# A change to a kernel

A Trainium2 kernel in raw Bass. Each change is traced through the code before it is run; then its result is given, and at the end why.

## The inputs

From the reference program:

~~~python
kernel_name = 'mk_macaron_d1_jaxref_r8_e076c8'
~~~

The reference program's inputs, by name, type and shape:

~~~text
L0_attn_hidden_states: float32 [8, 256, 256]
L0_attn_Wq: float32 [256, 192]
L0_attn_Wk: float32 [256, 192]
L0_attn_Wv: float32 [256, 384]
L0_attn_Wa: float32 [256, 6]
L0_attn_Wb: float32 [256, 6]
L0_attn_Wg: float32 [256, 384]
L0_attn_Wo: float32 [384, 256]
L0_attn_conv_wq: float32 [192, 4]
L0_attn_conv_wk: float32 [192, 4]
L0_attn_conv_wv: float32 [384, 4]
L0_attn_A_log: float32 [6]
L0_attn_dt_bias: float32 [6]
L0_attn_norm_weight: float32 [64]
L0_ffn_gate_w: float32 [8, 256]
L0_ffn_w1: float32 [8, 256, 176]
L0_ffn_w2: float32 [8, 176, 256]
L0_ffn_w3: float32 [8, 256, 176]
L0_ffn_sw1: float32 [256, 176]
L0_ffn_sw2: float32 [176, 256]
L0_ffn_sw3: float32 [256, 176]
~~~

## The kernel

This version passes the check below. Parts that the changes do not touch are left out, as marked.

~~~python
from contextlib import ExitStack
import concourse.bass as bass
from concourse import mybir
ALU = mybir.AluOpType
ACT = mybir.ActivationFunctionType
# ... lines 6 to 12 stand in the diff
NQ = P // CH
NG = B // NQ
NC = T // CH
NT = NG * NC
KD = D // P
NP = NT // 2
TOK = NT * P
E, HID = 8, 176
HT = (E * HID + HID + P - 1) // P
HF = HT * P
CHUNK = 512
NCHUNK = TOK // CHUNK
TPC = CHUNK // P
H, DK, DV = 6, 32, 64
QK, VD = H * DK, H * DV
FEAT = 2 * QK + VD
FM = FEAT // P
GAB = VD + 2 * H
KO = VD // P
INST = NT * H
IH = INST // 32
TAPS = 4
PAD = TAPS - 1
EARLY = 2
# ... lines 37 to 48 stand in the diff
    same = p[:, None] // CH == p[None, :] // CH
    c[:, C_ID:C_ID + P] = np.eye(P)
    c[:, C_TRI:C_TRI + P] = same & (p[:, None] <= p[None, :])
    c[:, C_STR:C_STR + P] = same & (p[:, None] > p[None, :])
    c[:, C_BLK:C_BLK + P] = same
    t = np.arange(CH)
    c[:, C_INC:C_INC + CH] = (p % CH)[:, None] <= t[None, :]
# ... lines 56 to 64 stand in the diff
    ctx = ExitStack()
# ... lines 66 to 73 stand in the diff
        return nc.alloc_sbuf_tensor_at(name, shape, dt, offset=base + off)
    def sem(name):
        return ctx.enter_context(nc.semaphore(name))
    KB = 1024
    xres = at("xres", 0, [P, NT, D])
# ... lines 79 to 88 stand in the diff
    o += 4 * NT * 2
    vareps = at("vareps", o, [P, NT])
    o += 4 * NT
    stdev = at("stdev", o, [P, NT])
    o += 4 * NT
# ... lines 94 to 97 left out
    o += 16 * D
    F = (o + 63) // 64 * 64
    triu = ident[:, C_TRI:C_TRI + P]
    strict = ident[:, C_STR:C_STR + P]
    blocks = ident[:, C_BLK:C_BLK + P]
# ... lines 103 to 108 stand in the diff
    ffn = []
    for f in range(2):
        t = {}
        for n, name in enumerate(["w1h", "w1l", "w3h", "w3l"]):
            t[name] = at(f"{name}_{f}", F + n * WB, [P, KD, HF], F32R)
        for n, name in enumerate(["w2h", "w2l"]):
            t[name] = at(f"{name}_{f}", F + (4 + n) * WB, [P, HT, D], F32R)
        r = F + 6 * WB
        early = r if f == 0 else 16 * KB
        t["r1"] = at(f"r1_{f}", early, [P, KD, HF])
        t["r3"] = at(f"r3_{f}", early + WB, [P, KD, HF])
        t["r2"] = at(f"r2_{f}", r + 2 * WB, [P, HT, D])
        C4 = 4 * CHUNK
        t["s"] = at(f"s_{f}", r, [P, 2, CHUNK])
        t["p"] = at(f"p_{f}", r + 2 * C4, [P, 2, CHUNK])
        t["a"] = at(f"a_{f}", r + 4 * C4, [P, 2, CHUNK])
# ... lines 125 to 142 stand in the diff
            t[name] = at(f"{name}_{f}", r, [P, NT])
# ... lines 144 to 151 stand in the diff
    wgab_r = at("wgab_r", FEND + 4 * KD * FEAT, [P, KD, GAB])
    o = FEND + 4 * KD * FEAT + 4 * KD * GAB
    wo_r = at("wo_r", o, [P, KO, D])
    AEND = o + 4 * KO * D
    woh = at("woh", F, [P, KO, D], F32R)
# ... lines 157 to 163 left out
    wqkvh = at("wqkvh", o, [P, KD, FEAT], F32R)
    wqkvl = at("wqkvl", o + 4 * KD * FEAT, [P, KD, FEAT], F32R)
    o += 8 * KD * FEAT
    wgabh = at("wgabh", o, [P, KD, GAB], F32R)
# ... lines 168 to 202 left out
    ol = at("ol", TL + 4 * SB, [P, NG, KO, P], F32R)
    R = at("R", XN, [P, NG, VD])
    rhsd = at("rhsd", TL, [P, INST, CH])
    ltn = at("ltn", TL, [P, INST, CH])
    sqs = [at("sq0", XN, [P, NT // 2, P]), at("sq1", TL + 4 * TOK, [P, NT // 2, P])]
    ysums = [ysum0, at("ysum1", TL, [P, B, T])] * (FM // 2)
    ysums[FM - 1] = at("ysum5", 40 * KB, [P, B, T])
    o = TL + 5 * SB
    assert o >= AEND and o >= TL + SL
# ... lines 212 to 214 left out
    o += 64
    nwt = at("nwt", o, [P, 1])
    kq = at("kq", 16 * KB, [P, 2, NT, QK])
    X = at("X", 16 * KB, [P, IH, CH, CH])
# ... lines 219 to 236 stand in the diff
        pe.matmul(dst, ll, rh, start=start, stop=False, **kw)
        pe.matmul(dst, lh, rl, start=False, stop=False, **kw)
        return pe.matmul(dst, lh, rh, start=False, stop=stop, **kw)
# ... lines 240 to 251 stand in the diff
            for key, w, sw, sm in (("r1", w1, sw1, "rw1"), ("r3", w3, sw3, "rw3")):
                for k in range(KD):
                    sp.dma_start(t[key][:, k, 0:RT].rearrange("p (e h) -> p e h", e=E),
                                 w[:, k * P:(k + 1) * P, :].rearrange("e p h -> p e h")).then_inc(s[sm], 16)
                    sp.dma_start(t[key][:, k, RT:RT + HID], sw[k * P:(k + 1) * P, :]).then_inc(s[sm], 16)
        def load_gate(f):
            for k in range(KD):
                sp.dma_start(ffn[f]["gr"][:, k, :], gate_w[k * P:(k + 1) * P, :]).then_inc(s["rgate"], 16)
        def load_down(f):
            t = ffn[f]
            n = RT // P
            sp.dma_start(t["r2"][:, 0:n, :],
                         w2.rearrange("e h d -> (e h) d").rearrange("(n p) d -> p n d", p=P)).then_inc(s["rw2"], 16)
# ... lines 265 to 271 stand in the diff
            r = slice(k * P, (k + 1) * P)
            sp.dma_start(wqkv_r[:, k, 0:QK], wq[r, :]).then_inc(s["rattn"], 16)
            sp.dma_start(wqkv_r[:, k, QK:2 * QK], wk[r, :]).then_inc(s["rattn"], 16)
            sp.dma_start(wqkv_r[:, k, 2 * QK:FEAT], wv[r, :]).then_inc(s["rattn"], 16)
            sp.dma_start(wgab_r[:, k, 0:VD], wg[r, :]).then_inc(s["rattn"], 16)
            sp.dma_start(wgab_r[:, k, VD:VD + H], wa[r, :]).then_inc(s["rattn"], 16)
            sp.dma_start(wgab_r[:, k, VD + H:GAB], wb[r, :]).then_inc(s["rattn"], 16)
        sp.dma_start(wo_r[:, :, :], wo.rearrange("(k p) d -> p k d", p=P)).then_inc(s["rattn"], 16)
        row = 0
        for w, rows in ((cwq, QK), (cwk, QK), (cwv, VD)):
            done = 0
            while done < rows:
                m, p0 = divmod(row, P)
                n = min(P - p0, rows - done)
                sp.dma_start(cw[p0:p0 + n, m, :], w[done:done + n, :]).then_inc(s["small_in"], 16)
                done += n
                row += n
        sp.dma_start(alog[:, :], a_log).then_inc(s["small_in"], 16)
# ... lines 290 to 295 stand in the diff
            for q in range(NQ):
                sp.dma_start(tri_out[q, n].rearrange("n s t -> s n t"),
                             ltn[CH * q:CH * q + CH, n, :]).then_inc(s["tri_w"], 16)
        sp.wait_ge(s["tri_w"], 16 * NQ * NG)
        sp.dma_start(X[:, :, :, :].rearrange("p h s t -> p (h s t)"),
                     tri_out.rearrange("q (n h) s t -> (q n) (h s t)", h=IH)).then_inc(s["tri_r"], 16)
        sp.wait_ge(s["inv_ok"], 2)
        sp.dma_start(inv_in.rearrange("q (n h) s t -> (q n) (h s t)", h=IH),
                     U[:, :, :, :].rearrange("p h s t -> p (h s t)")).then_inc(s["inv_w"], 16)
        sp.wait_ge(s["inv_w"], 16)
        for sm, c in (("inv_a", slice(0, EARLY)), ("inv_r", slice(EARLY, NC))):
            for g in range(NG):
                n = slice((g * NC + c.start) * H, (g * NC + c.stop) * H)
                for q in range(NQ):
                    sp.dma_start(tt[CH * q:CH * q + CH, n, :],
                                 inv_in[q, n].rearrange("n s t -> s n t")).then_inc(s[sm], 16)
        load_up(1)
        sp.wait_ge(s["o_ok"], NC)
# ... lines 314 to 333 stand in the diff
                for k in range(KD):
# ... lines 335 to 365 stand in the diff
            with pe.Fori(0, NCHUNK) as i:
                c = bass.ds(i * CHUNK, CHUNK)
                steps = HT * NCHUNK * f + i * HT
                def down(j):
                    pe.wait_ge(s["alo_ok"], steps + j + 2)
                    if j == 0:
                        pe.wait_ge(s["res_ok"], 1 + i + NCHUNK * f)
                    for q in range(TPC):
                        dst = ps[:, 6 + q // 2, (q % 2) * D:(q % 2 + 1) * D]
                        tok = slice(q * P, (q + 1) * P)
                        mm = acc3(pe, dst, t["ahi"][:, j % 3, tok], t["alo"][:, j % 3, tok],
                                  t["w2h"][:, j, :], t["w2l"][:, j, :],
                                  j == 0 and q % 2 == 0, j == HT - 1, skip_group_check=True)
                    mm.then_inc(s["ystep"], 1)
                for j in range(HT):
                    hid = slice(j * P, (j + 1) * P)
                    pe.wait_ge(s["silu_ok"], 1 + steps + max(j - 1, 0))
                    for k in range(KD):
                        mm = acc3(pe, ps[:, j % 2, :], t["w1h"][:, k, hid], t["w1l"][:, k, hid],
                                  xhi[:, k, c], xlo[:, k, c], k == 0, k == KD - 1)
# ... lines 386 to 395 stand in the diff
                down(HT - 1)
        def project():
            pe.wait_ge(s["xlo_ok"], 2 * NP)
            pe.wait_ge(s["attn_lo"], 2)
# ... lines 400 to 406 left out
            def features(m):
                for ch in range(NCHUNK):
                    n = bank()
                    c = slice(ch * CHUNK, (ch + 1) * CHUNK)
                    f = slice(m * P, (m + 1) * P)
                    for k in range(KD):
                        mm = acc3(pe, ps[:, n, :], wqkvh[:, k, f], wqkvl[:, k, f], xhi[:, k, c], xlo[:, k, c],
                                  k == 0, k == KD - 1)
                    mm.then_inc(s["pj_ok"], 1)
            def gate_tiles(r):
                for i in range(4 * r, 4 * r + 4):
                    n = bank()
                    c = slice(i * P, (i + 1) * P)
                    for k in range(KD):
                        mm = acc3(pe, ps[:, n, 0:GAB], xhi[:, k, c], xlo[:, k, c], wgabh[:, k, :], wgabl[:, k, :],
                                  k == 0, k == KD - 1)
                    mm.then_inc(s["pj_ok"], 1)
            def turn(m):
                pe.wait_ge(s["conv_ok"], m + 1)
                for r in range(4):
                    if m > 0:
                        pe.wait_ge(s["tq_ev"], 4 * (m - 1) + r + 1)
                    for i in range(4):
                        g, c = divmod(4 * r + i, NC)
                        mm = pe.transpose(ps[:, 4 + r, i * P:(i + 1) * P],
# ... lines 432 to 445 left out
        def decays():
# ... lines 447 to 449 left out
            for r, m in enumerate((triu, strict, blocks)):
                mm = pe.matmul(ps[:, 0, r * INST:(r + 1) * INST], m, gall, start=True, stop=True)
# ... lines 452 to 461 left out
        def grams(turn):
# ... lines 463 to 466 left out
            for i in range(INST):
# ... lines 468 to 476 left out
                for q in range(NQ):
                    r = slice(CH * q, CH * q + CH)
                    mm = pe.matmul(ps[r, bank, (i % 8) * 2 * CH:(i % 8 + 1) * 2 * CH], kT[r, n, f], kq[r, :, n, f],
# ... lines 480 to 482 left out
        def chunk_steps():
# ... lines 484 to 494 left out
            def predict(c):
                pe.wait_ge(s["S_ok"], c)
                for g, h, r, v in each():
                    mm = pe.matmul(ps[r, g, v], kT[r, g * NC + c, h * DK:(h + 1) * DK], S[r, c % 2, g, v],
                                   start=True, stop=True)
                mm.then_inc(s["r_ok"], 1)
            def within(c):
                for g, h, r, v in each():
                    mm = pe.matmul(ps[r, 4 + g, v], dec[r, (g * NC + c) * H + h, :], dlt[r, g, v],
                                   start=(c == 0 and h == 0), stop=True, skip_group_check=True)
                mm.then_inc(s["o_ok"], 1)
            def turn(c):
                pe.wait_ge(s["on_ok"], c + 1)
                for g in range(NG):
                    if c > 0:
                        pe.wait_ge(s["wo_ev"], NG * (c - 1) + g + 1)
                    for k in range(KO):
                        mm = pe.transpose(ps[:, 6 + g, k * P:(k + 1) * P],
# ... lines 513 to 515 left out
            def deltas(c):
# ... lines 517 to 519 left out
                for g, h, r, v in each():
                    mm = pe.matmul(ps[r, 2 + g, v], tt[r, (g * NC + c) * H + h, :], R[r, g, v],
# ... lines 522 to 528 left out
            def update(c):
                for g, h, r, v in each():
                    mm = pe.matmul(ps[r, g, v], qkv[r, g * NC + c, QK + h * DK:QK + (h + 1) * DK],
                                   dlt[r, g, v], start=True, stop=True)
                mm.then_inc(s["su_ok"], 1)
            def project_out(c):
                for g in range(NG):
                    pe.wait_ge(s["ol_ok"], NG * c + g + 1)
                    for k in range(KO):
                        mm = acc3(pe, ps[:, 6 + g, 0:D], oh[:, g, k, :], ol[:, g, k, :],
# ... lines 539 to 558 left out
        pe.sem_inc(s["ystep"], 1)
# ... lines 560 to 565 left out
        feed_forward(1)
    @block.scalar
    def _(act):
        def layernorm(ph):
# ... lines 570 to 604 stand in the diff
                    act.wait_ge(s["a_ok"], steps + j + 2)
                    act.wait_ge(s["ystep"], 1 + steps + max(j - 2, 0))
                    act.copy(t["ahi"][:, j % 3, :], t["a"][:, j % 2, :]).then_inc(s["ahi_ok"], 1)
                for j in range(HT):
                    act.wait_ge(s["h_ok"], steps + j + 1)
                    act.wait_ge(s["p_ok"], 1 + steps + max(j - 1, 0))
                    act.activation(t["s"][:, j % 2, :], ps[:, j % 2, :], ACT.Silu).then_inc(s["silu_ok"], 1)
                    if j >= 1:
                        high(j - 1)
                high(HT - 1)
        def project():
            act.wait_ge(s["rattn"], 16 * 13)
            act.wait_ge(s["res_ok"], 1 + NCHUNK)
            act.copy(wqkvh[:, :, :], wqkv_r[:, :, :]).then_inc(s["attn_hi"], 1)
            act.copy(wgabh[:, :, :], wgab_r[:, :, :]).then_inc(s["attn_hi"], 1)
            act.wait_ge(s["wo_sc"], 1)
            act.copy(woh[:, :, :], wo_r[:, :, :]).then_inc(s["wo_sc"], 1)
        def convolve():
            act.wait_ge(s["small_in"], 16 * 11)
# ... lines 624 to 631 left out
            def features(m):
                for ch in range(NCHUNK):
                    n = job[0]
                    job[0] += 1
                    g, half = divmod(ch, 2)
# ... lines 637 to 694 left out
        def chunk_steps():
# ... lines 696 to 702 left out
            def high(c):
                for g in range(NG):
                    act.wait_ge(s["ot_ok"], NG * c + g + 1)
                    if c > 0:
                        act.wait_ge(s["wo_ok"], NG * (c - 1) + g + 1)
                    act.copy(oh[:, g, :, :].rearrange("p k t -> p (k t)"),
                             ps[:, 6 + g, 0:KO * P]).then_inc(s["oh_ok"], 1)
            def deltas(c):
                act.wait_ge(s["d_ok"], c + 1)
                act.copy(dlt[:, :, :], ps[:, 2:4, 0:VD]).then_inc(s["dlt_ok"], 1)
            def deviation(c):
                cs = slice(c * NG * H, (c + 1) * NG * H)
# ... lines 715 to 722 left out
                if c < NC:
                    deltas(c)
                if 0 < c <= NC:
                    deviation(c - 1)
# ... lines 727 to 742 stand in the diff
        def split_weights(f):
            t = ffn[f]
            RT = (E + 1) * HID
            for raw in ("r1", "r3"):
                pool.memset(t[raw][:, :, RT:HF], 0.0).then_inc(s["padz"], 1)
# ... lines 748 to 770 stand in the diff
                    pool.wait_ge(s["ahi_ok"], steps + j + 1)
                    pool.tensor_tensor(t["alo"][:, j % 3, :], t["a"][:, j % 2, :],
                                       t["ahi"][:, j % 3, :].bitcast(F32), ALU.subtract).then_inc(s["alo_ok"], 1)
        def attention():
            pool.wait_ge(s["res_ok"], 1 + NCHUNK)
            pool.memset(cb[:, :, :, 0:PAD], 0.0).then_inc(s["cbz"], 1)
            pool.wait_ge(s["attn_hi"], 2)
            pool.tensor_tensor(wqkvl[:, :, :], wqkv_r[:, :, :], wqkvh[:, :, :].bitcast(F32),
                               ALU.subtract).then_inc(s["attn_lo"], 1)
            pool.tensor_tensor(wgabl[:, :, :], wgab_r[:, :, :], wgabh[:, :, :].bitcast(F32),
                               ALU.subtract).then_inc(s["attn_lo"], 1)
            pool.wait_ge(s["wo_sc"], 2)
            pool.tensor_tensor(wol[:, :, :], wo_r[:, :, :], woh[:, :, :].bitcast(F32),
                               ALU.subtract).then_inc(s["wo_sc"], 1)
# ... lines 785 to 788 left out
            pool.tensor_tensor(rhsd[:, :, :], gall.unsqueeze(2).broadcast_to((P, INST, CH)),
                               incl.unsqueeze(1).broadcast_to((P, INST, CH)), ALU.mult).then_inc(s["rhsd_ok"], 1)
            pool.wait_ge(s["cum_ok"], 1 + INST * CH // 512)
            pool.wait_ge(s["dec_ok"], INST * CH // 512)
            pool.tensor_tensor(ltn[:, :, :], dec[:, :, :], nstrict.unsqueeze(1).broadcast_to((P, INST, CH)),
                               ALU.mult).then_inc(s["mask_ok"], 1)
            pool.wait_ge(s["mask_ok"], 1)
            pool.tensor_tensor(dec[:, :, :], dec[:, :, :], incl.unsqueeze(1).broadcast_to((P, INST, CH)),
                               ALU.mult).then_inc(s["mask_ok"], 1)
# ... lines 798 to 812 left out
        def first_rows():
# ... lines 814 to 816 left out
            for c in range(CH - 1):
                rows, cols = min(c + 1, POOL_ROWS), CH - 1 - c
                tmp = tmpP[:, :, 0:rows * cols].rearrange("p h (j i) -> p h j i", j=rows)
                pool.tensor_tensor(tmp, X[:, :, c:c + 1, c + 1:CH].broadcast_to((P, IH, rows, cols)),
                                   U[:, :, 0:rows, c:c + 1].broadcast_to((P, IH, rows, cols)),
                                   ALU.mult).then_inc(s["row_ok"], 1)
# ... lines 823 to 831 left out
        pool.sem_inc(s["alo_ok"], 1)
# ... lines 833 to 836 left out
        pool.wait_ge(s["inv_w"], 16)
# ... lines 838 to 840 left out
    def _(v):
        chain = [0]
        def link(ins):
            chain[0] += 1
            ins.then_inc(s["dch"], 1)
# ... lines 846 to 862 stand in the diff
                if n >= 4:
                    v.wait_ge(s["tr_ok"], NT * ph + n - 3)
                v.tensor_scalar(xn[:, n % 4, :], xres[:, n, :], moments[:, n, 0:1], rstd[:, n:n + 1],
                                ALU.subtract, ALU.mult).then_inc(s["xn_ok"], 1)
            for n in range(4):
                normal(n)
            for m in range(NP):
                v.wait_ge(s["xhi_ok"], NP * ph + m + 1)
                c = slice(m * 2 * P, (m + 1) * 2 * P)
                v.tensor_tensor(xlo[:, :, c], ps[:, m % 4, :].rearrange("p (k t) -> p k t", k=KD),
                                xhi[:, :, c].bitcast(F32), ALU.subtract).then_inc(s["xlo_ok"], 1)
                for n in (2 * m + 4, 2 * m + 5):
                    if n < NT:
# ... lines 876 to 944 stand in the diff
                v.wait_ge(s["tap_ok"], m + 1)
                v.wait_ge(s["cbz"], 1)
                for i in range(1, PAD):
                    link(v.scalar_tensor_tensor(out=ysums[m][:, :, :], in0=cb[:, m % 2, :, i:i + T],
                                                scalar=cw[:, m, i:i + 1], in1=ysums[m][:, :, :],
                                                op0=ALU.mult, op1=ALU.add))
            def last_tap(m):
                if m > 0:
                    v.wait_ge(s["tq_ok"], 4 * m)
                for b in range(B):
                    g, q = divmod(b, NQ)
# ... lines 956 to 961 left out
            def square_sums(m):
                per = P // DK
                for r in range(2):
                    v.wait_ge(s["sq_ok"], 2 * m + r + 1)
                    v.tensor_reduce(ss_qk[:, r * NT // 2:(r + 1) * NT // 2, m * per:(m + 1) * per],
                                    sqs[r][:, :, :].rearrange("p n (h d) -> p n h d", d=DK), AX_X,
                                    ALU.add).then_inc(s["l2_ss"], 1)
            def softplus_in():
                v.wait_ge(s["pj_ev"], (FM - 1) * NCHUNK + NT)
# ... lines 971 to 991 left out
                link(v.scalar_tensor_tensor(out=m_["sp"][:, :, :], in0=m_["z"][:, :, :], scalar=0.0,
                                            in1=m_["lnw"][:, :, :], op0=ALU.max, op1=ALU.add))
# ... lines 994 to 1016 left out
            for r in range(2):
                half = slice(r * NT // 2, (r + 1) * NT // 2)
# ... lines 1019 to 1037 left out
        def triangles():
# ... lines 1039 to 1048 left out
            for c in range(POOL_ROWS, CH - 1):
                rows, cols = c + 1 - POOL_ROWS, CH - 1 - c
                tmp = tmpU[:, :, 0:rows * cols].rearrange("p h (j i) -> p h j i", j=rows)
                mine = slice(POOL_ROWS, c + 1)
# ... lines 1053 to 1059 left out
        def chunk_steps():
# ... lines 1061 to 1063 left out
            def residues(c):
# ... lines 1065 to 1073 left out
                if c < NC - 1:
                    gt = ge[:, 2, :].rearrange("p (n h) -> p n h", h=H)[:, c:NT:NC, :].unsqueeze(3).broadcast_to(
# ... lines 1076 to 1078 left out
            def low(c):
                for g in range(NG):
                    v.wait_ge(s["oh_ok"], NG * c + g + 1)
                    v.tensor_tensor(ol[:, g, :, :].rearrange("p k t -> p (k t)"), ps[:, 6 + g, 0:KO * P],
                                    oh[:, g, :, :].rearrange("p k t -> p (k t)").bitcast(F32),
                                    ALU.subtract).then_inc(s["ol_ok"], 1)
            def mean_square(c):
# ... lines 1086 to 1092 left out
                v.tensor_scalar(rms, rms, 1.0 / DV, EPS, ALU.mult, ALU.add).then_inc(s["ost_ok"], 1)
            def state(c):
# ... lines 1095 to 1097 left out
                else:
                    v.tensor_tensor(S[:, (c + 1) % 2, :, :], tmpS[:, :, :], ps[:, 0:2, 0:VD], ALU.add).then_inc(s["S_ok"], 1)
            def normalize(c):
                ov = qkv[:, c:NT:NC, 2 * QK:FEAT]
                ov4 = ov.rearrange(heads, h=H)
                std = small["ostd"][:, :, :].rearrange(flat)[:, c * NG * H:(c + 1) * NG * H]
                v.wait_ge(s["osd_ok"], c + 1)
                link(v.reciprocal(std, std))
                r4 = std.rearrange("p (g h) -> p g h", g=NG).unsqueeze(3).broadcast_to((P, NG, H, DV))
                link(v.tensor_tensor(ov4, ov4, r4, ALU.mult))
                v.tensor_tensor(ov, ov, silug[:, c:NT:NC, :], ALU.mult).then_inc(s["on_ok"], 1)
            def residual(c):
                for g in range(NG):
# ... lines 1111 to 1119 stand in the diff
                    mean_square(c - 1)
                if c < NC - 1:
                    state(c)
                if 0 < c <= NC:
# ... lines 1124 to 1130 stand in the diff
        feed_forward(0)
        v.wait_ge(s["res_ok"], 1 + NCHUNK)
        v.wait_ge(s["small_in"], 16 * 11)
        v.wait_ge(s["rattn"], 16 * 13)
        v.tensor_scalar(wo_r[:, :, :], wo_r[:, :, :], nwt[:, 0:1], None, ALU.mult).then_inc(s["wo_sc"], 1)
# ... lines 1136 to 1145 left out
def kernel(**inputs):
# ... lines 1147 to 1152 left out
    for name in [f"L0_attn_{n}" for n in _INS] + [f"L0_ffn_{n}" for n in _FFN] + ["constants"]:
# ... lines 1154 to 1162 left out
        args.append(nc.dram_tensor(f"in_{name}_dram", a.shape, _mybir.dt.from_np(a.dtype), kind="ExternalInput").ap())
    args.append(nc.dram_tensor("out_0_dram", (B, T, D), _mybir.dt.float32, kind="ExternalOutput").ap())
# ... lines 1165 to 1167 left out
~~~

## The check

Each version is built for the chip and then run in the instruction-level simulator with its race detector on. The run must end, and the outputs must be finite and agree with the reference within bounds. A version can fail by a data race, a semaphore race, a deadlock, NaN or inf, wrong values, a read of memory that it has not written, or a refusal by the build. The simulator fills memory that was never written with NaN and refuses most reads of bytes that still belong to an earlier tile. The race detector takes semaphore waits and drains, with what follows from them, as order. Queue order serves between TensorE's matmuls and transposes, except in the row-tile case below; on another engine it does not order a compute instruction's write after an earlier compute instruction's read, whatever the distance. It also counts as data races, when nothing orders them, two engines on one PSUM bank and 32-partition quadrant, reads included; two matmuls from different row tiles of one tiling mode into one bank and quadrant; and two Pool instructions in which different Q7 cores both read or both write the same 16 partitions, the cores being counted from each operand's start partition. A wait on an engine's compute instruction covers its earlier compute instructions. Most reads of SBUF or PSUM bytes last written under another tensor's name are refused, padding included.

## Change 1, to the kernel above

~~~diff
--- before.py
+++ after.py
@@ -6,7 +6,6 @@
 AX_X = mybir.AxisListType.X
 F32 = mybir.dt.float32
 F32R = mybir.dt.float32r
-BF16 = mybir.dt.bfloat16
 P = 128
 B, T, D = 8, 256, 256
 CH = 32
@@ -37,12 +36,26 @@
 POOL_ROWS = 3
 ROUTE = E + 1
 EPS = 1e-5
+RING = 4
+assert (HT - 1) % RING == 0
+def slot(j):
+    return j % RING if j < HT - 1 else RING
+def pieces(j):
+    out, p = [], 0
+    while p < P:
+        e = min((j * P + p) // HID, E)
+        q = P if e == E else min(P, (e + 1) * HID - j * P)
+        out.append((p, q, e))
+        p = q
+    return out
+def arrived(j, upto=None):
+    return 16 * sum(len(pieces(m)) for m in range(HT if upto is None else upto + 1) if slot(m) == slot(j))
 C_ID, C_TRI, C_STR, C_BLK = 0, P, 2 * P, 3 * P
 C_INC = 4 * P
 C_NST = C_INC + CH
 C_TIE = C_NST + CH
-C_SEL = C_TIE + E * E
-C_ALL = C_SEL + HF
+C_THR = C_TIE + E * E
+C_ALL = C_THR + E
 def constants(np):
     c = np.zeros((P, C_ALL), np.float32)
     p = np.arange(P)
@@ -56,9 +69,7 @@
     c[:, C_NST:C_NST + CH] = -1.0 * ((p % CH)[:, None] < t[None, :])
     e = np.arange(E)
     c[:, C_TIE:C_TIE + E * E] = (e[None, :] < e[:, None]).reshape(1, E * E)
-    j = np.arange(HF)
-    for r in range(3 * ROUTE):
-        c[r, C_SEL:C_SEL + HF] = (j // HID == r % ROUTE) & (j < (E + 1) * HID)
+    c[:, C_THR:C_THR + E] = e + 0.5 - (E - 2)
     return c
 def macaron(nc, x, wq, wk, wv, wg, wa, wb, wo, cwq, cwk, cwv, a_log, dt_bias, nw, gate_w,
             w1, w2, w3, sw1, sw2, sw3, consts, out):
@@ -66,8 +77,7 @@
     base = (nc.sbuf_base + 63) // 64 * 64
     room = nc.sbuf_usable_end - base
     def at(name, off, shape, dt=F32):
-        size = 2 if dt == BF16 else 4
-        n = size
+        n = 4
         for s in shape[1:]:
             n *= s
         assert off + n <= room, (name, off + n, room)
@@ -79,10 +89,8 @@
     xhi = at("xhi", 16 * KB, [P, KD, TOK], F32R)
     xlo = at("xlo", 32 * KB, [P, KD, TOK], F32R)
     o = 48 * KB
-    ident = at("ident", o, [P, 4 * P + 2 * CH + E * E])
-    o += 4 * (4 * P + 2 * CH + E * E)
-    identb = at("identb", o, [P, P], BF16)
-    o += 2 * P
+    ident = at("ident", o, [P, C_ALL])
+    o += 4 * C_ALL
     stats = at("stats", o, [P, NT, 6])
     o += 4 * NT * 6
     moments = at("moments", o, [P, NT, 2])
@@ -103,6 +111,7 @@
     incl = ident[:, C_INC:C_INC + CH]
     nstrict = ident[:, C_NST:C_NST + CH]
     tie = ident[:, C_TIE:C_TIE + E * E]
+    places = ident[:, C_THR:C_THR + E]
     WB = 4 * KD * HF
     W2B = 4 * HT * D
     assert WB == W2B
@@ -125,18 +134,16 @@
         t["ahi"] = at(f"ahi_{f}", r + 6 * C4, [P, 3, CHUNK], F32R)
         t["alo"] = at(f"alo_{f}", r + 9 * C4, [P, 3, CHUNK], F32R)
         r += 3 * WB
-        t["sel"] = at(f"sel_{f}", r, [P, HF], BF16)
-        r += 2 * HF
-        t["cT"] = at(f"cT_{f}", r, [P, TOK], BF16)
-        r += 2 * TOK
+        t["cring"] = at(f"cring_{f}", r, [P, RING + 1, CHUNK])
+        r += 4 * (RING + 1) * CHUNK
         t["sT"] = at(f"sT_{f}", r, [P, TOK])
         t["gt"] = at(f"gt_{f}", r, [P, NT, E, E])
-        t["eq"] = at(f"eq_{f}", r + 4 * NT * E * E, [P, NT, E, E])
+        t["cT"] = at(f"cT_{f}", r, [P, TOK])
         r += 4 * TOK
         for name in ["gr", "gh", "gl"]:
             t[name] = at(f"{name}_{f}", r, [P, KD, E], F32 if name == "gr" else F32R)
             r += 4 * KD * E
-        for name in ["sc", "rank", "ss"]:
+        for name in ["sc", "rank", "less", "ss"]:
             t[name] = at(f"{name}_{f}", r, [P, NT, E])
             r += 4 * NT * E
         for name in ["cs", "cr"]:
@@ -144,8 +151,6 @@
             r += 4 * NT
         t["c9"] = at(f"c9_{f}", r, [P, NT, ROUTE])
         r += 4 * NT * ROUTE
-        t["c3"] = at(f"c3_{f}", r, [P, NT, 3 * ROUTE], BF16)
-        r += 2 * NT * 3 * ROUTE
         ffn.append(t)
     FEND = (r + 63) // 64 * 64
     wqkv_r = at("wqkv_r", FEND, [P, KD, FEAT])
@@ -219,18 +224,19 @@
     U = at("U", 16 * KB + SL, [P, IH, CH, CH])
     S = at("S", 42 * KB, [P, 2, NG, VD])
     ps = ctx.enter_context(nc.psum_tensor("ps", [P, 8, 512], F32))
+    comb = [nc.dram_tensor(f"comb_{f}", [ROUTE, TOK], F32, kind="Internal").ap() for f in range(2)]
     tri_out = nc.dram_tensor("tri_out", [NQ, INST, CH, CH], F32, kind="Internal").ap()
     inv_in = nc.dram_tensor("inv_in", [NQ, INST, CH, CH], F32, kind="Internal").ap()
-    names = ("x_in const_in rw1 rw3 rw2 rgate rattn small_in x_out tri_w tri_r inv_w inv_a inv_r "
-             "const_ok w1h_ok w3h_ok w2h_ok w1l_ok w3l_ok w2l_ok wgt_hi wgt_lo attn_hi attn_lo wo_sc "
-             "ln_var ln_sd xn_ok tr_ok xhi_ok xlo_ok "
-             "sc_ok sig_ok scT_ok c3_ok c3T_ok cT_ok "
-             "h_ok uc_ok silu_ok p_ok a_ok ahi_ok alo_ok ystep y_ok res_ok "
+    names = ("x_in0 x_in1 const_in rw1 rw3 rw2 rgate rattn small_in x_out tri_w tri_r inv_w inv_a inv_r "
+             "w1h_ok w3h_ok w2h_ok w1l_ok w3l_ok w2l_ok wgt_hi wgt_lo attn_hi attn_lo wo_sc "
+             "st_ok ln_var ln_sd xn_ok tr_ok xhi_ok xlo_ok "
+             "sc_ok sig_ok scT_ok c9_ok c9T_ok cTa_ok cTb_ok comb_w "
+             "h_ok u_ok silu_ok p_ok a_ok ahi_ok alo_ok ystep y_ok res_ok "
              "padz cbz pj_ok pj_ev tap_ok conv_ok sq_ok tq_ok tq_ev dch "
              "l2_ss l2_sd z_ok ez_ok w_ok lnw_ok g_ok cum_ok ge_ok rhsd_ok dec_ok beta_ok kb_ok qk_ok "
              "kT_ok qT_ok mask_ok gm_ok gm_ev gm_n scaled_ok u_init row_ok inv_ok "
              "r_ok R_ok d_ok dlt_ok o_ok o_ev su_ok S_ok ost_ok osd_ok on_ok ot_ok oh_ok ol_ok wo_ok wo_ev kE_ok").split()
-    s = {n: sem(n) for n in names}
+    s = {n: sem(n) for n in names + [f"cr{r}" for r in range(RING + 1)]}
     def gview(r):
         return r.rearrange("p (c b t) -> p c b t", c=TPC, b=NQ)
     def acc3(pe, dst, lh, ll, rh, rl, start, stop, **kw):
@@ -240,12 +246,6 @@
     block = ctx.enter_context(nc.Block())
     @block.sync
     def _(sp):
-        for b in range(B):
-            g, q = divmod(b, NQ)
-            sp.dma_start(xres[CH * q:CH * q + CH, g * NC:(g + 1) * NC, :],
-                         x[b].rearrange("(c t) d -> t c d", t=CH)).then_inc(s["x_in"], 16)
-        sp.dma_start(ident[:, :], consts[:, 0:C_SEL]).then_inc(s["const_in"], 16)
-        sp.dma_start(ffn[0]["sT"][:, 0:HF], consts[:, C_SEL:C_ALL]).then_inc(s["const_in"], 16)
         RT = E * HID
         def load_up(f):
             t = ffn[f]
@@ -265,7 +265,37 @@
             sp.dma_start(t["r2"][:, n, :], sw2[0:P, :]).then_inc(s["rw2"], 16)
             sp.wait_ge(s["padz"], 3 * (f + 1))
             sp.dma_start(t["r2"][0:HID - P, n + 1, :], sw2[P:HID, :]).then_inc(s["rw2"], 16)
+        sp.dma_start(ident[:, :], consts[:, :]).then_inc(s["const_in"], 16)
+        def expert_weights(f):
+            t = ffn[f]
+            def tile(i, j):
+                for p0, p1, e in pieces(j):
+                    sp.dma_start(t["cring"][p0:p1, slot(j), :],
+                                 comb[f][e:e + 1, bass.ds(i * CHUNK, CHUNK)].broadcast_to((p1 - p0, CHUNK))
+                                 ).then_inc(s[f"cr{slot(j)}"], 16)
+            for r in range(2):
+                half = slice(r * TOK // 2, (r + 1) * TOK // 2)
+                sp.wait_ge(s[("cTa_ok", "cTb_ok")[r]], f + 1)
+                sp.dma_start(comb[f][:, half], t["cT"][0:ROUTE, half]).then_inc(s["comb_w"], 16)
+            sp.wait_ge(s["comb_w"], 32 * (f + 1))
+            first = list(range(RING)) + [HT - 1]
+            for j in first:
+                tile(0, j)
+            with sp.Fori(0, NCHUNK - 1) as i:
+                for j in range(HT):
+                    sp.wait_ge(s["a_ok"], HT * NCHUNK * f + i * HT + j + 2)
+                    if j < HT - 1 - RING:
+                        tile(i, j + RING)
+                    else:
+                        tile(i + 1, slot(j) if j < HT - 1 else j)
+            for j in range(HT - 1 - RING):
+                sp.wait_ge(s["a_ok"], HT * (NCHUNK * (f + 1) - 1) + j + 2)
+                tile(NCHUNK - 1, j + RING)
         load_gate(0)
+        for b in range(B):
+            g, q = divmod(b, NQ)
+            sp.dma_start(xres[CH * q:CH * q + CH, g * NC:(g + 1) * NC, :],
+                         x[b].rearrange("(c t) d -> t c d", t=CH)).then_inc(s[f"x_in{g}"], 16)
         load_up(0)
         load_down(0)
         for k in range(KD):
@@ -290,6 +320,7 @@
         sp.dma_start(dtb[:, :], dt_bias).then_inc(s["small_in"], 16)
         for r in range(P // DV):
             sp.dma_start(nwt[r * DV:(r + 1) * DV, :], nw).then_inc(s["small_in"], 16)
+        expert_weights(0)
         for g in range(NG):
             n = slice(g * INST // NG, (g + 1) * INST // NG)
             sp.wait_ge(s["gm_ev"], (g + 1) * INST // 8 // NG)
@@ -314,20 +345,35 @@
         load_down(1)
         sp.wait_ge(s["wo_ev"], NT)
         load_gate(1)
-        sp.dma_start(ffn[1]["sT"][:, 0:HF], consts[:, C_SEL:C_ALL]).then_inc(s["const_in"], 16)
-        sp.wait_ge(s["res_ok"], 1 + 2 * NCHUNK)
-        for b in range(B):
-            g, q = divmod(b, NQ)
-            sp.dma_start(out[b].rearrange("(c t) d -> t c d", t=CH),
-                         xres[CH * q:CH * q + CH, g * NC:(g + 1) * NC, :]).then_inc(s["x_out"], 16)
-        sp.wait_ge(s["x_out"], 16 * B)
+        expert_weights(1)
+        for i in range(NCHUNK):
+            sp.wait_ge(s["res_ok"], 1 + NCHUNK + i + 1)
+            g, half = divmod(i, NCHUNK // NG)
+            for q in range(NQ):
+                tok = slice(half * TPC * CH, (half + 1) * TPC * CH)
+                sp.dma_start(out[g * NQ + q, tok].rearrange("(c t) d -> t c d", t=CH),
+                             xres[CH * q:CH * q + CH, i * TPC:(i + 1) * TPC, :]).then_inc(s["x_out"], 16)
+        sp.wait_ge(s["x_out"], 16 * NQ * NCHUNK)
     @block.tensor
     def _(pe):
         def layernorm(ph):
             if ph == 0:
-                pe.wait_ge(s["const_in"], 32)
+                pe.wait_ge(s["const_in"], 16)
+            f, route = divmod(ph, 2)
+            def scores(i):
+                t = ffn[f]
+                if i == 0:
+                    pe.wait_ge(s["wgt_lo"], f + 1)
+                pe.wait_ge(s["xlo_ok"], NP * ph + (i + 1) * TPC // 2)
+                for k in range(KD):
+                    c = slice(i * CHUNK, (i + 1) * CHUNK)
+                    mm = acc3(pe, ps[0:E, 4 + i, :], t["gh"][:, k, :], t["gl"][:, k, :], xhi[:, k, c], xlo[:, k, c],
+                              k == 0, k == KD - 1)
+                mm.then_inc(s["sc_ok"], 1)
             for n in range(NT):
                 m = n // 2
+                if route == 0 and n in (6, 10, 14):
+                    scores((n - 6) // 4)
                 pe.wait_ge(s["xn_ok"], NT * ph + n + 1)
                 if n % 2 == 0 and m >= 4:
                     pe.wait_ge(s["xlo_ok"], NP * ph + m - 3)
@@ -335,31 +381,25 @@
                     mm = pe.transpose(ps[:, m % 4, k * 2 * P + (n % 2) * P:k * 2 * P + (n % 2) * P + P],
                                       xn[:, n % 4, k * P:(k + 1) * P], ident[:, C_ID:C_ID + P])
                 mm.then_inc(s["tr_ok"], 1)
+            if route == 0:
+                scores(NCHUNK - 1)
         def route(f):
             t = ffn[f]
-            ph = 2 * f
-            pe.wait_ge(s["xlo_ok"], NP * (ph + 1))
-            pe.wait_ge(s["wgt_lo"], f + 1)
-            for i in range(NCHUNK):
-                for k in range(KD):
-                    c = slice(i * CHUNK, (i + 1) * CHUNK)
-                    mm = acc3(pe, ps[0:E, i, :], t["gh"][:, k, :], t["gl"][:, k, :], xhi[:, k, c], xlo[:, k, c],
-                              k == 0, k == KD - 1)
-                mm.then_inc(s["sc_ok"], 1)
             pe.wait_ge(s["sig_ok"], NCHUNK * (f + 1))
             for n in range(NT):
-                mm = pe.transpose(ps[:, 4, n * E:(n + 1) * E], t["sT"][0:E, n * P:(n + 1) * P],
+                mm = pe.transpose(ps[:, 0, n * E:(n + 1) * E], t["sT"][0:E, n * P:(n + 1) * P],
                                   ident[0:E, C_ID:C_ID + E])
             mm.then_inc(s["scT_ok"], 1)
-            pe.wait_ge(s["c3_ok"], f + 1)
-            half = NT // 2
+            pe.wait_ge(s["c9_ok"], f + 1)
             for n in range(NT):
-                v = ps[0:3 * ROUTE, 5 + n // half, :].bitcast(BF16)
-                mm = pe.transpose(v[:, (n % half) * P:(n % half + 1) * P], t["c3"][:, n, :], identb[:, :])
-            mm.then_inc(s["c3T_ok"], 1)
-            pe.wait_ge(s["cT_ok"], 2 * (f + 1))
-            for w in "132":
-                pe.wait_ge(s[f"w{w}l_ok"], f + 1)
+                mm = pe.transpose(ps[0:ROUTE, 4 + n // TPC, (n % TPC) * P:(n % TPC + 1) * P], t["c9"][:, n, :],
+                                  ident[:, C_ID:C_ID + P])
+                if n % (NT // 2) == NT // 2 - 1:
+                    mm.then_inc(s["c9T_ok"], 1)
+            pe.wait_ge(s["cTa_ok"], f + 1)
+            pe.wait_ge(s["cTb_ok"], f + 1)
+            for w, n in (("1", KD), ("3", 1), ("2", 1)):
+                pe.wait_ge(s[f"w{w}l_ok"], n * (f + 1))
         def feed_forward(f):
             t = ffn[f]
             route(f)
@@ -386,10 +426,9 @@
                     mm.then_inc(s["h_ok"], 1)
                     pe.wait_ge(s["a_ok"], 1 + steps + max(j - 1, 0))
                     for k in range(KD):
-                        acc3(pe, ps[:, 2 + j % 2, :], t["w3h"][:, k, hid], t["w3l"][:, k, hid],
-                             xhi[:, k, c], xlo[:, k, c], k == 0, k == KD - 1)
-                    pe.matmul(ps[:, 4 + j % 2, :], t["sel"][0:3 * ROUTE, hid], t["cT"][0:3 * ROUTE, c],
-                              start=True, stop=True).then_inc(s["uc_ok"], 1)
+                        mm = acc3(pe, ps[:, 2 + j % 2, :], t["w3h"][:, k, hid], t["w3l"][:, k, hid],
+                                  xhi[:, k, c], xlo[:, k, c], k == 0, k == KD - 1)
+                    mm.then_inc(s["u_ok"], 1)
                     if j >= 2:
                         down(j - 2)
                 down(HT - 2)
@@ -570,35 +609,43 @@
             act.wait_ge(s["ln_var"], ph + 1)
             act.activation(stdev[:, :], vareps[:, :], ACT.Sqrt).then_inc(s["ln_sd"], 1)
             if ph == 2:
-                act.wait_ge(s["w1l_ok"], 2)
+                high_part(1, "2")
+                act.wait_ge(s["w1l_ok"], 2 * KD)
                 act.wait_ge(s["w3l_ok"], 2)
             for m in range(NP):
+                if ph == 0 and m in (NP - 3, NP - 2):
+                    high_part(0, "1", m - (NP - 3))
                 act.wait_ge(s["tr_ok"], NT * ph + 2 * m + 2)
                 act.copy(xhi[:, :, m * 2 * P:(m + 1) * 2 * P],
                          ps[:, m % 4, :].rearrange("p (k t) -> p k t", k=KD)).then_inc(s["xhi_ok"], 1)
-        def high_part(f, w):
+                if ph != 1 and m in (3, 5, 7):
+                    sigmoid(ph // 2, (m - 3) // 2)
+            if ph != 1:
+                sigmoid(ph // 2, NCHUNK - 1)
+        def sigmoid(f, i):
+            act.wait_ge(s["sc_ok"], NCHUNK * f + i + 1)
+            act.activation(ffn[f]["sT"][0:E, i * CHUNK:(i + 1) * CHUNK], ps[0:E, 4 + i, :],
+                           ACT.Sigmoid).then_inc(s["sig_ok"], 1)
+        def high_part(f, w, k=None):
             t = ffn[f]
             if f == 1:
                 act.wait_ge(s["wo_ev"], NT)
             act.wait_ge(s["padz"], 3 * (f + 1))
             act.wait_ge(s["rw" + w], (48 if w == "2" else 64) * (f + 1))
-            act.copy(t[f"w{w}h"][:, :, :], t["r" + w][:, :, :]).then_inc(s[f"w{w}h_ok"], 1)
+            part = slice(None) if k is None else slice(k, k + 1)
+            act.copy(t[f"w{w}h"][:, part, :], t["r" + w][:, part, :]).then_inc(s[f"w{w}h_ok"], 1)
         def high_gate(f):
             t = ffn[f]
             act.wait_ge(s["rgate"], 32 * (f + 1))
             act.copy(t["gh"][:, :, :], t["gr"][:, :, :]).then_inc(s["wgt_hi"], 1)
         def feed_forward(f):
             t = ffn[f]
-            for i in range(NCHUNK):
-                act.wait_ge(s["sc_ok"], NCHUNK * f + i + 1)
-                if i == 0:
-                    act.wait_ge(s["const_ok"], 2 + f)
-                act.activation(t["sT"][0:E, i * CHUNK:(i + 1) * CHUNK], ps[0:E, i, :],
-                               ACT.Sigmoid).then_inc(s["sig_ok"], 1)
             if f == 0:
                 high_part(0, "3")
-            high_part(f, "2")
-            act.wait_ge(s["cT_ok"], 2 * (f + 1))
+                high_part(0, "2")
+            act.wait_ge(s["c9T_ok"], 2 * (f + 1))
+            act.copy(t["cT"][0:ROUTE, TOK // 2:TOK],
+                     ps[0:ROUTE, 6:8, :].rearrange("p b t -> p (b t)")).then_inc(s["cTb_ok"], 1)
             with act.Fori(0, NCHUNK) as i:
                 steps = HT * NCHUNK * f + i * HT
                 def high(j):
@@ -727,16 +774,16 @@
         act.sem_inc(s["silu_ok"], 1)
         high_gate(0)
         layernorm(0)
-        high_part(0, "1")
         feed_forward(0)
         project()
         layernorm(1)
         convolve()
         chunk_steps()
-        high_part(1, "1")
+        for k in range(KD):
+            high_part(1, "1", k)
         high_part(1, "3")
+        high_gate(1)
         layernorm(2)
-        high_gate(1)
         feed_forward(1)
     @block.gpsimd
     def _(pool):
@@ -748,23 +795,24 @@
             if f == 1:
                 pool.wait_ge(s["o_ok"], NC)
             pool.memset(t["r2"][:, HT - 1, :], 0.0).then_inc(s["padz"], 1)
-            def low(w):
-                pool.wait_ge(s[f"w{w}h_ok"], f + 1)
-                pool.tensor_tensor(t[f"w{w}l"][:, :, :], t["r" + w][:, :, :], t[f"w{w}h"][:, :, :].bitcast(F32),
-                                   ALU.subtract).then_inc(s[f"w{w}l_ok"], 1)
+            def low(w, k=None):
+                pool.wait_ge(s[f"w{w}h_ok"], f + 1 if k is None else KD * f + k + 1)
+                part = slice(None) if k is None else slice(k, k + 1)
+                pool.tensor_tensor(t[f"w{w}l"][:, part, :], t["r" + w][:, part, :],
+                                   t[f"w{w}h"][:, part, :].bitcast(F32), ALU.subtract).then_inc(s[f"w{w}l_ok"], 1)
             def low_gate():
                 pool.wait_ge(s["wgt_hi"], f + 1)
                 pool.tensor_tensor(t["gl"][:, :, :], t["gr"][:, :, :], t["gh"][:, :, :].bitcast(F32),
                                    ALU.subtract).then_inc(s["wgt_lo"], 1)
             if f == 0:
                 low_gate()
-            low("1")
+                low("1", 0)
+            low("1", 1)
             if f == 1:
                 low_gate()
             low("2")
         def feed_forward(f):
             t = ffn[f]
-            pool.wait_ge(s["cT_ok"], 2 * (f + 1))
             with pool.Fori(0, NCHUNK) as i:
                 steps = HT * NCHUNK * f + i * HT
                 for j in range(HT):
@@ -846,17 +894,19 @@
             v.wait_ge(s["dch"], chain[0])
         def layernorm(ph):
             if ph == 0:
-                v.wait_ge(s["x_in"], 16 * B)
-            for n in range(NT):
-                e = v.bn_stats(stats[:, n, :], xres[:, n, :])
-            link(e)
+                for n in range(NT):
+                    if n % NC == 0:
+                        v.wait_ge(s[f"x_in{n // NC}"], 16 * NQ)
+                    e = v.bn_stats(stats[:, n, :], xres[:, n, :])
+                e.then_inc(s["st_ok"], 1)
+            v.wait_ge(s["st_ok"], (1, 1 + NCHUNK, 1 + NCHUNK + NC)[ph])
             for n in range(NT):
                 e = v.bn_aggr(moments[:, n, :], stats[:, n, :])
             link(e)
             v.tensor_scalar(vareps[:, :], moments[:, :, 1], EPS, None, ALU.add).then_inc(s["ln_var"], 1)
             if ph == 2:
                 low_part(1)
-                v.wait_ge(s["w1l_ok"], 2)
+                v.wait_ge(s["w1l_ok"], 2 * KD)
             v.wait_ge(s["ln_sd"], ph + 1)
             link(v.reciprocal(rstd[:, :], stdev[:, :]))
             def normal(n):
@@ -876,69 +926,67 @@
                         normal(n)
         def low_part(f):
             t = ffn[f]
+            if f == 1:
+                v.wait_ge(s["w1h_ok"], KD + 1)
+                v.tensor_tensor(t["w1l"][:, 0, :], t["r1"][:, 0, :], t["w1h"][:, 0, :].bitcast(F32),
+                                ALU.subtract).then_inc(s["w1l_ok"], 1)
             v.wait_ge(s["w3h_ok"], f + 1)
             v.tensor_tensor(t["w3l"][:, :, :], t["r3"][:, :, :], t["w3h"][:, :, :].bitcast(F32),
                             ALU.subtract).then_inc(s["w3l_ok"], 1)
         def route(f):
             t = ffn[f]
             v.wait_ge(s["scT_ok"], f + 1)
-            link(v.tensor_copy(t["sc"][:, :, :], ps[:, 4, 0:NT * E].rearrange("p (n e) -> p n e", e=E)))
+            link(v.tensor_copy(t["sc"][:, :, :], ps[:, 0, 0:NT * E].rearrange("p (n e) -> p n e", e=E)))
             over = t["sc"][:, :, :].unsqueeze(2).broadcast_to((P, NT, E, E))
             mine = t["sc"][:, :, :].unsqueeze(3).broadcast_to((P, NT, E, E))
-            v.tensor_tensor(t["gt"][:, :, :, :], over, mine, ALU.is_gt)
-            link(v.tensor_tensor(t["eq"][:, :, :, :], over, mine, ALU.is_equal))
-            eqf = t["eq"][:, :, :, :].rearrange("p n a b -> p n (a b)")
-            link(v.tensor_tensor(eqf, eqf, tie.unsqueeze(1).broadcast_to((P, NT, E * E)), ALU.mult))
-            link(v.tensor_tensor(t["gt"][:, :, :, :], t["gt"][:, :, :, :], t["eq"][:, :, :, :], ALU.add))
-            link(v.tensor_reduce(t["rank"][:, :, :], t["gt"][:, :, :, :], AX_X, ALU.add))
-            link(v.tensor_scalar(t["rank"][:, :, :], t["rank"][:, :, :], 1.5, None, ALU.is_lt))
+            link(v.tensor_tensor(t["gt"][:, :, :, :], over, mine, ALU.is_ge))
+            gtf = t["gt"][:, :, :, :].rearrange("p n a b -> p n (a b)")
+            link(v.tensor_tensor(gtf, gtf, tie.unsqueeze(1).broadcast_to((P, NT, E * E)), ALU.mult))
+            v.tensor_reduce(t["rank"][:, :, :], t["gt"][:, :, :, :], AX_X, ALU.add)
+            link(v.tensor_reduce(t["less"][:, :, :], t["gt"][:, :, :, :].rearrange("p n a b -> p n b a"), AX_X,
+                                 ALU.add))
+            link(v.tensor_tensor(t["rank"][:, :, :], t["rank"][:, :, :], t["less"][:, :, :], ALU.subtract))
+            link(v.tensor_tensor(t["rank"][:, :, :], t["rank"][:, :, :],
+                                 places.unsqueeze(1).broadcast_to((P, NT, E)), ALU.is_lt))
             link(v.tensor_tensor(t["ss"][:, :, :], t["rank"][:, :, :], t["sc"][:, :, :], ALU.mult))
             link(v.tensor_reduce(t["cs"][:, :], t["ss"][:, :, :], AX_X, ALU.add))
             link(v.tensor_scalar(t["cs"][:, :], t["cs"][:, :], 1e-20, None, ALU.add))
             link(v.reciprocal(t["cr"][:, :], t["cs"][:, :]))
-            link(v.tensor_scalar(t["cr"][:, :], t["cr"][:, :], 2.5 * 0.5, None, ALU.mult))
             v.memset(t["c9"][:, :, E:ROUTE], 0.5)
-            link(v.tensor_tensor(t["c9"][:, :, 0:E], t["ss"][:, :, :],
-                                 t["cr"][:, :].unsqueeze(2).broadcast_to((P, NT, E)), ALU.mult))
-            for r in range(3):
-                part = t["c3"][:, :, r * ROUTE:(r + 1) * ROUTE]
-                e = v.tensor_copy(part, t["c9"][:, :, :])
-                if r < 2:
-                    link(e)
-                    link(v.tensor_tensor(t["c9"][:, :, :], t["c9"][:, :, :], part, ALU.subtract))
-            e.then_inc(s["c3_ok"], 1)
-            v.wait_ge(s["c3T_ok"], f + 1)
-            for r in range(2):
-                v.tensor_copy(t["cT"][0:3 * ROUTE, r * TOK // 2:(r + 1) * TOK // 2],
-                              ps[0:3 * ROUTE, 5 + r, :].bitcast(BF16)).then_inc(s["cT_ok"], 1)
+            v.scalar_tensor_tensor(out=t["c9"][:, :, 0:E], in0=t["ss"][:, :, :], scalar=2.5 * 0.5,
+                                   in1=t["cr"][:, :].unsqueeze(2).broadcast_to((P, NT, E)),
+                                   op0=ALU.mult, op1=ALU.mult).then_inc(s["c9_ok"], 1)
             if f == 0:
                 low_part(0)
+            v.wait_ge(s["c9T_ok"], 2 * f + 1)
+            v.tensor_copy(t["cT"][0:ROUTE, 0:TOK // 2],
+                          ps[0:ROUTE, 4:6, :].rearrange("p b t -> p (b t)")).then_inc(s["cTa_ok"], 1)
         def feed_forward(f):
             t = ffn[f]
-            if f == 0:
-                v.wait_ge(s["const_in"], 32)
-                v.tensor_copy(identb[:, :], ident[:, C_ID:C_ID + P]).then_inc(s["const_ok"], 1)
-                v.tensor_copy(t["sel"][0:3 * ROUTE, :], t["sT"][0:3 * ROUTE, 0:HF]).then_inc(s["const_ok"], 1)
-            else:
-                v.wait_ge(s["const_in"], 48)
-                v.tensor_copy(t["sel"][0:3 * ROUTE, :], t["sT"][0:3 * ROUTE, 0:HF]).then_inc(s["const_ok"], 1)
             route(f)
             with v.Fori(0, NCHUNK) as i:
                 steps = HT * NCHUNK * f + i * HT
                 for j in range(HT):
                     v.wait_ge(s["silu_ok"], steps + j + 2)
-                    v.wait_ge(s["uc_ok"], steps + j + 1)
+                    v.wait_ge(s["u_ok"], steps + j + 1)
                     v.wait_ge(s["a_ok"], 1 + steps + max(j - 1, 0))
                     v.tensor_tensor(t["p"][:, j % 2, :], t["s"][:, j % 2, :], ps[:, 2 + j % 2, :],
                                     ALU.mult).then_inc(s["p_ok"], 1)
                     v.wait_ge(s["p_ok"], steps + j + 2)
                     v.wait_ge(s["alo_ok"], 1 + steps + max(j - 1, 0))
-                    v.tensor_tensor(t["a"][:, j % 2, :], t["p"][:, j % 2, :], ps[:, 4 + j % 2, :],
+                    v.wait_ge(s[f"cr{slot(j)}"], arrived(j) * NCHUNK * f + i * arrived(j) + arrived(j, j))
+                    v.tensor_tensor(t["a"][:, j % 2, :], t["p"][:, j % 2, :], t["cring"][:, slot(j), :],
                                     ALU.mult).then_inc(s["a_ok"], 1)
                 v.wait_ge(s["ystep"], 1 + steps + HT)
                 xr = xres[:, bass.ds(i * TPC, TPC), :]
                 v.tensor_tensor(xr, xr, ps[:, 6:8, :].rearrange("p b (q d) -> p (b q) d", d=D),
                                 ALU.add).then_inc(s["res_ok"], 1)
+                if f == 0:
+                    v.wait_ge(s["res_ok"], i + 2)
+                    for q in range(TPC):
+                        e = v.bn_stats(stats[:, bass.ds(i * TPC + q, 1), :].rearrange("p n c -> p (n c)"),
+                                       xres[:, bass.ds(i * TPC + q, 1), :].rearrange("p n d -> p (n d)"))
+                    e.then_inc(s["st_ok"], 1)
         def convolve():
             m_ = small
             def taps(m):
@@ -1111,9 +1159,17 @@
                     n = g * NC + c
                     v.wait_ge(s["wo_ok"], NG * c + g + 1)
                     v.tensor_tensor(xres[:, n, :], xres[:, n, :], ps[:, 6 + g, 0:D], ALU.add).then_inc(s["wo_ev"], 1)
+            def statistics(c):
+                v.wait_ge(s["wo_ev"], NG * (c + 1))
+                for g in range(NG):
+                    n = g * NC + c
+                    e = v.bn_stats(stats[:, n, :], xres[:, n, :])
+                e.then_inc(s["st_ok"], 1)
             for c in range(NC + 2):
                 if c < NC:
                     residues(c)
+                if c >= 3:
+                    statistics(c - 3)
                 if c >= 2:
                     low(c - 2)
                 if 0 < c <= NC:
@@ -1124,7 +1180,7 @@
                     normalize(c - 1)
                 if c >= 2:
                     residual(c - 2)
-            v.wait_ge(s["wo_ev"], NT)
+            statistics(NC - 1)
         for n in ("p_ok", "a_ok", "res_ok"):
             v.sem_inc(s[n], 1)
         layernorm(0)
~~~

### Trace

1. Hunks in order.
 - Constants: BF16, `C_SEL` and `identb` go. `RING`, `slot`, `pieces`, `arrived` and `C_THR` (8 columns) arrive.
 - FFN buffers: `sel`, bf16 `cT`, `eq` and `c3` go. `cring` [P,5,512], fp32 `cT` (over `sT` and `gt`) and `less` arrive.
 - DRAM `comb`; semaphores x_in0/1, st_ok, c9_ok, c9T_ok, cTa_ok, cTb_ok, comb_w, u_ok, cr0..cr4.
 - Sync: new load order, `expert_weights`, output per chunk.
 - Tensor: scores move into `layernorm` (banks 4-7); route uses bank 0, then 4-7; the selector matmul goes.
 - Scalar: sigmoid inside `layernorm`; `high_part` by k; half of `cT`.
 - Pool: `low("1", k)`; the cT_ok wait goes.
 - Vector: incremental `bn_stats`, part of w1l, new ranking, `cring` multiply, `statistics`.

2. Constants. HT=13, HF=1664, NT=16, NP=8, NCHUNK=4, TPC=4. `(HT - 1) % RING` is 12 % 4 = 0. Expert boundaries cut tiles 1, 2, 4, 5, 6, 8 and 9 in two; 0, 3, 7, 10, 11 and 12 are single. Tile 10 ends at 1408 = 8*176, and tile 12 is all row E. Every tile covers partitions 0..127. Totals per chunk: slot0 80, slot1 96, slot2 80, slot3 48, slot4 16.

3. Can the ring overwrite a slot in use, or a cr wait be met by the wrong DMA? First trip: tiles 0..3 and 12. In the loop, j=0 waits `a_ok` >= 2 (initial 1 plus step 0), then issues tile 4 to slot 0; j=7 issues tile 11; j=8..11 issue tiles 0..3 of chunk i+1; j=12 issues tile 12 of i+1. The tail issues tiles 4..11 of chunk 3, so each tile appears once per chunk. The Vector step j reads the slot only after `arrived(j) * NCHUNK * f + i * arrived(j) + arrived(j, j)`: for f=0, i=1, j=5 that is 96+64=160, exactly chunk 0 plus tiles 1 and 5. The next DMA to that slot needs the `a_ok` that follows this wait, so only one tile's pieces are outstanding per semaphore and the wait asks for all of them. For f=1 the base is 4 chunks. Closed.

4. Who writes `comb` and `cT` first? Vector copies banks 4-5 to `cT[0:9, 0:1024]` (cTa_ok), Scalar banks 6-7 to the rest (cTb_ok). Sync waits each, writes `comb`, waits 32*(f+1), then reads. The two writes have one full-count wait. All nine rows are written.

5. `cT` overlaps `gt` (bytes 0..4095) and `sT`. Vector writes the lower half after the linked `less` reduction, whose wait also covers the unlinked `rank` reduction. Scalar's half covers upper `sT`; PE's reads of it precede scT_ok, then c9_ok, then c9T_ok, which Scalar awaits. `gt` itself is written after scT_ok. Ordered.

6. Scores inside `layernorm`: is there a cycle? At n=6 PE waits xlo_ok 2; transposes 0..5 are out, enough for m=0 and 1. At n=10 it needs 4 with m=0..4 transposed; at n=14 it needs 6; afterwards 8. Scalar does sigmoid 0 after m=3, which needs n=7, behind scores(0); sigmoids 1 and 2 stand likewise behind n=11 and n=15. `high_part(0, "1", k)` at m=5 and 6 needs padz 3 and rw1 64: Pool memsets before `low_gate`, and Sync issues these loads without waiting on PE. wgt_lo needs `high_gate(0)`, before Scalar's `layernorm(0)`. No cycle.

7. Banks. Transposes use 0-3, scores 4-7, and each sigmoid reads after sc_ok. Route writes bank 0 after sig_ok 4, and scores(3) had awaited xlo_ok 8, so its readers are done. c9 transposes reuse 4-7 after sigmoid. c9T_ok rises at n=7 (banks 4, 5 finished) and n=15. Vector reads 4-5 while PE writes 6-7: different banks, which the Trainium skill's PSUM page permits. PE awaits cTa_ok and cTb_ok before `down` touches 6-7. The K=8 transposes and later K=128 matmuls in bank 0 are separated by c9_ok.

8. Ranking. `gt[a,b]` = (s_b >= s_a) and b<a. `rank` minus `less` is R-L; the true rank is R + 7 - a - L. Below 1.5 means R-L < a - 5.5, and `e + 0.5 - (E - 2)` is e - 5.5. Ties go to the lower index, as before. The factor 1.25 moved into `scalar_tensor_tensor`. The c9 memset is covered by the c9_ok wait that follows.

9. Vector no longer waits on const_in but reads `tie` and `places`. PE waits const_in 16 before its first transpose; scT_ok follows and Vector waits on it. The order is transitive.

10. w1 split. w1h_ok: 2 per f. Pool waits 1, 2, then 4; Vector waits 3 for k=0 of f=1. w1l_ok: two from Pool, then one Pool and one Vector, total 4. Waits at 4 (PE, Scalar, Vector) need both increments, so neither can stand in for the other. PE's wait at 2 comes before f=1 work exists. r1_1 lies over `xhi`, and Scalar's xhi copy in phase 2 waits 4 and w3l 2. Closed.

11. Phase 2 progress. Scalar: `high_part(1,"1")`, "3", `high_gate(1)` (rgate 64, loaded after wo_ev 16), sqrt, `high_part(1,"2")` (rw2 96), then w1l. Pool `low("1",1)` precedes its `low_gate`; Vector `low_part(1)` follows ln_var. Each awaited item is issued earlier on its own queue. In f=0, Vector's `low_part(0)` sits before the c9T wait and needs w3h from Scalar, which waits on loads only.

12. Statistics. st_ok: 1 at first, 4 in FFN 0, 8 in attention; waits 1, 5 and 13 match. FFN 0 waits `res_ok` i+2, its own residual add. `statistics(c-3)` follows `residual(c-3)` with wait NG*(c+1). Rewriting `stats` follows the linked `bn_aggr`. The later xres writes follow the st_ok waits. `bn_stats` gets [P,256] and [P,6] views.

13. Output. i=1 gives g=0, half=1: tokens 128..255, xres tiles 4..7, correct. res_ok i+6 counts the initial 1 and FFN 0's four. x_out is 16*16=256.

14. FFN scratch: s, p, a, ahi and alo over r1_0/r3_0 (24576 of 26624 bytes). The Pool wait removed is replaced by `ahi_ok`, which depends on h_ok, behind PE's w1l/w3l/w2l waits.

15. Space. FFN bytes from F: 119808+10240+8192+192+2048+128+576 = 141184, against 138720 (138752 rounded up); AEND lies 12384 above. F itself drops by about 224. `assert o >= AEND` and the end of the small tensors depend on TL, SB and offsets that are left out, so neither the limit nor the overlays on `wqkv_r` can be formed. This remains open.

16. Weighing. No fault is found in ordering, counts or values. The riskiest new access is the Vector read of `cring`, closed by the cr wait in step 3 together with the `a_ok` gate. What remains is the unseen allocation. The forecast is that the version passes.

Verdict before the run: it passes the check (chance of passing: 80 in 100).

### Result

The version passed the check.

## Why change 1 passed

A near version failed with a semaphore race:

~~~text
SemaphoreRace: SP (I-223) waits for semaphore $138 cT_ok >= 1, which can be met by DVE (I-5651) (incremented it to 1) and also by Activation (I-4603) (incremented it to 2): on hardware the wait may pass after either.
~~~

From that version to this one (the hunks that bear on the fault; 3 others are left out):

~~~diff
--- before.py
+++ after.py
@@ -233,5 +231,5 @@
              "w1h_ok w3h_ok w2h_ok w1l_ok w3l_ok w2l_ok wgt_hi wgt_lo attn_hi attn_lo wo_sc "
              "st_ok ln_var ln_sd xn_ok tr_ok xhi_ok xlo_ok "
-             "sc_ok sig_ok scT_ok c9_ok c9T_ok cT_ok comb_w "
+             "sc_ok sig_ok scT_ok c9_ok c9T_ok cTa_ok cTb_ok comb_w "
              "h_ok u_ok silu_ok p_ok a_ok ahi_ok alo_ok ystep y_ok res_ok "
              "padz cbz pj_ok pj_ev tap_ok conv_ok sq_ok tq_ok tq_ev dch "
@@ -278,5 +276,5 @@
             for r in range(2):
                 half = slice(r * TOK // 2, (r + 1) * TOK // 2)
-                sp.wait_ge(s["cT_ok"], 2 * f + r + 1)
+                sp.wait_ge(s[("cTa_ok", "cTb_ok")[r]], f + 1)
                 sp.dma_start(comb[f][:, half], t["cT"][0:ROUTE, half]).then_inc(s["comb_w"], 16)
             sp.wait_ge(s["comb_w"], 32 * (f + 1))
@@ -399,5 +397,6 @@
                 if n % (NT // 2) == NT // 2 - 1:
                     mm.then_inc(s["c9T_ok"], 1)
-            pe.wait_ge(s["cT_ok"], 2 * (f + 1))
+            pe.wait_ge(s["cTa_ok"], f + 1)
+            pe.wait_ge(s["cTb_ok"], f + 1)
             for w, n in (("1", KD), ("3", 1), ("2", 1)):
                 pe.wait_ge(s[f"w{w}l_ok"], n * (f + 1))
@@ -647,6 +646,5 @@
             act.wait_ge(s["c9T_ok"], 2 * (f + 1))
             act.copy(t["cT"][0:ROUTE, TOK // 2:TOK],
-                     ps[0:ROUTE, 6:8, :].rearrange("p b t -> p (b t)")).then_inc(s["cT_ok"], 1)
-            act.wait_ge(s["cT_ok"], 2 * (f + 1))
+                     ps[0:ROUTE, 6:8, :].rearrange("p b t -> p (b t)")).then_inc(s["cTb_ok"], 1)
             with act.Fori(0, NCHUNK) as i:
                 steps = HT * NCHUNK * f + i * HT
@@ -957,13 +954,12 @@
             link(v.reciprocal(t["cr"][:, :], t["cs"][:, :]))
             v.memset(t["c9"][:, :, E:ROUTE], 0.5)
-            link(v.scalar_tensor_tensor(out=t["c9"][:, :, 0:E], in0=t["ss"][:, :, :], scalar=2.5 * 0.5,
-                                        in1=t["cr"][:, :].unsqueeze(2).broadcast_to((P, NT, E)),
-                                        op0=ALU.mult, op1=ALU.mult))
-            v.sem_inc(s["c9_ok"], 1)
+            v.scalar_tensor_tensor(out=t["c9"][:, :, 0:E], in0=t["ss"][:, :, :], scalar=2.5 * 0.5,
+                                   in1=t["cr"][:, :].unsqueeze(2).broadcast_to((P, NT, E)),
+                                   op0=ALU.mult, op1=ALU.mult).then_inc(s["c9_ok"], 1)
             if f == 0:
                 low_part(0)
             v.wait_ge(s["c9T_ok"], 2 * f + 1)
             v.tensor_copy(t["cT"][0:ROUTE, 0:TOK // 2],
-                          ps[0:ROUTE, 4:6, :].rearrange("p b t -> p (b t)")).then_inc(s["cT_ok"], 1)
+                          ps[0:ROUTE, 4:6, :].rearrange("p b t -> p (b t)")).then_inc(s["cTa_ok"], 1)
         def feed_forward(f):
             t = ffn[f]
~~~

The easiest place to break is the hand-over of `cT` to Sync. Two engines fill it: Vector copies banks 4-5 into `0:TOK // 2`, Scalar copies banks 6-7 into `TOK // 2:TOK`, and nothing orders one copy after the other. Sync stores the halves to `comb` one at a time, the lower half first.

The near version let both copies increment `cT_ok`, while Sync waited `2 * f + r + 1`. For f=0, r=0 that is 1, a value either copy can supply. The message says so: SP I-223 waits for `cT_ok >= 1`, which DVE I-5651 and also Activation I-4603 can meet. If Scalar finished first, Sync would store a lower half that Vector had not yet written (not run).

Here `("cTa_ok", "cTb_ok")[r]` gives each half a semaphore with one incrementing instruction per f, and the wait is `f + 1`. PE waits for both before `down` reuses banks 6-7. The rule comes from the message and the check's wording: a partial-count wait must not be reachable by different unordered increments.

`w1l_ok` also has two engines for f=1, but its waits there are for the full `2 * KD` = 4, which needs both.

On a chip. No chip run of this version is shown, and a pass in the simulator leaves that open.

The trace in hindsight. The forecast was right. Step 4 decided the riskiest hand-over: it matched Vector with cTa_ok, Scalar with cTb_ok and a Sync wait on each, though without asking what one shared count would do. Step 10 did ask that for `w1l_ok`, and step 3 for the ring counts, which recount correctly (80, 96, 80, 48, 16; 160 at i=1, j=5).

Step 11 is false where it says Scalar's w3h "waits on loads only": `high_part` also has `act.wait_ge(s["padz"], 3 * (f + 1))`, met by Pool's memsets. No cycle follows, since those memsets come before Pool's gate wait.

Step 15 rested on left-out offsets; its sums recount (141184, 138720, 12384, and 224 before F is rounded up), and the pass settles that the layout builds and runs. Step 16 named `cring` as the riskiest read; the near run points to `cT`.

To carry over. When a copy is split between two engines and a consumer takes the halves one at a time, check that each partial wait can be met only by its own half's increment; one shared count with equal increments serves only waits for the full total, unless the other half's increment is ordered after the wait or after the increments that the wait counts.
